# Set-up phase of the two-round GNN kernel: per-round pipelining of the weight fusion, later preparation of the second round's bias rows, and a deferred degree store

A Trainium2 kernel in raw Bass, reviewed for correctness before it was run.

## The reference

~~~python
import numpy as np
import jax
import jax.numpy as jnp
def _softmax(x, axis=-1):
    return jax.nn.softmax(x, axis=axis)
def _gelu(x):
    return jax.nn.gelu(x, approximate=True)
def _silu(x):
    return jax.nn.silu(x)
def _sigmoid(x):
    return jax.nn.sigmoid(x)
def _layernorm(x, axis=-1, eps=1e-05):
    m = jnp.mean(x, axis=axis, keepdims=True)
    v = jnp.var(x, axis=axis, keepdims=True)
    return (x - m) / jnp.sqrt(v + eps)
def _scatter_add(tgt, idx, src, axis=0):
    return tgt.at[idx].add(src)
def _segment_sum(src, seg, n):
    return jax.ops.segment_sum(src, seg, n)
kernel_name = 'mk_gnn_resnorm_d1_gnn_r64_f66c49'
def setup_inputs(seed: int=0):
    np.random.seed(seed)
    _w = jnp.asarray
    def _rec_inputs():
        import jax
        import jax.numpy as jnp
        _gk = jax.random.key(seed)
        x = -0.000202 + 1 * jax.random.normal(jax.random.fold_in(_gk, 1), (100000, 128), jnp.float32)
        src = jax.random.randint(jax.random.fold_in(_gk, 2), (25000,), 0, 100000, jnp.int32)
        dst = jax.random.randint(jax.random.fold_in(_gk, 3), (25000,), 0, 100000, jnp.int32)
        _o = jnp.argsort(dst, stable=True)
        src = src[_o]
        dst = dst[_o]
        return (x, src, dst)
    x, src, dst = _rec_inputs()
    def _L0_gnn_setup():
        import jax, jax.numpy as jnp
        import numpy as np
        N_NODES = 50000
        N_EDGES = 12500
        H = 128
        T = 2
        key = jax.random.key(seed)
        ks = jax.random.split(key, 8)
        s = 0.05
        return {'h': jax.random.normal(ks[0], (N_NODES, H), jnp.float32), 'edges': jax.random.randint(ks[1], (N_EDGES, 2), 0, N_NODES, jnp.int64), 'W_msg': jax.random.normal(ks[2], (T, 2 * H, 2 * H), jnp.float32) * s, 'b_msg': jax.random.normal(ks[3], (T, 2 * H), jnp.float32) * s, 'W_ih': jax.random.normal(ks[4], (T, 3 * H, 2 * H), jnp.float32) * s, 'W_hh': jax.random.normal(ks[5], (T, 3 * H, H), jnp.float32) * s, 'b_ih': jax.random.normal(ks[6], (T, 3 * H), jnp.float32) * s, 'b_hh': jax.random.normal(ks[7], (T, 3 * H), jnp.float32) * s}
    _L0_gnn_all = _L0_gnn_setup()
    _L0_gnn_in = {k: v for k, v in _L0_gnn_all.items() if k in ('W_msg', 'b_msg', 'W_ih', 'W_hh', 'b_ih', 'b_hh')}
    del _L0_gnn_all
    return {'x': x, 'src': src, 'dst': dst, 'L0_gnn_W_msg': _L0_gnn_in['W_msg'], 'L0_gnn_b_msg': _L0_gnn_in['b_msg'], 'L0_gnn_W_ih': _L0_gnn_in['W_ih'], 'L0_gnn_W_hh': _L0_gnn_in['W_hh'], 'L0_gnn_b_ih': _L0_gnn_in['b_ih'], 'L0_gnn_b_hh': _L0_gnn_in['b_hh']}
def reference(x, src, dst, L0_gnn_W_msg, L0_gnn_b_msg, L0_gnn_W_ih, L0_gnn_W_hh, L0_gnn_b_ih, L0_gnn_b_hh):
    import jax
    import jax.numpy as jnp
    def _L0_gnn_ref(h, edges, W_msg, b_msg, W_ih, W_hh, b_ih, b_hh):
        import jax, jax.numpy as jnp
        import numpy as np
        N_NODES = 50000
        N_EDGES = 12500
        H = 128
        T = 2
        n_nodes, hd = h.shape
        src, dst = (edges[:, 0], edges[:, 1])
        deg = jax.ops.segment_sum(jnp.ones(edges.shape[0], h.dtype), dst, num_segments=n_nodes)
        has_msg = (deg > 0)[:, None]
        for t in range(W_msg.shape[0]):
            m_in = jnp.concatenate([h[src], h[dst]], axis=-1)
            m = m_in @ W_msg[t].T + b_msg[t]
            agg = jax.ops.segment_sum(m, dst, num_segments=n_nodes)
            gi = agg @ W_ih[t].T + b_ih[t]
            gh = h @ W_hh[t].T + b_hh[t]
            ir, iz, inn = (gi[:, :hd], gi[:, hd:2 * hd], gi[:, 2 * hd:])
            hr, hz, hn = (gh[:, :hd], gh[:, hd:2 * hd], gh[:, 2 * hd:])
            r = jax.nn.sigmoid(ir + hr)
            z = jax.nn.sigmoid(iz + hz)
            n = jnp.tanh(inn + r * hn)
            h_new = (1.0 - z) * n + z * h
            h = jnp.where(has_msg, h_new, h)
        return h
    edge_index_t = jnp.stack([src, dst], axis=1)
    x = _layernorm(x + _L0_gnn_ref(x, edge_index_t, L0_gnn_W_msg, L0_gnn_b_msg, L0_gnn_W_ih, L0_gnn_W_hh, L0_gnn_b_ih, L0_gnn_b_hh), axis=-1)
    return x
_drawn_inputs = setup_inputs
def setup_inputs(seed=0):
    import zlib
    import numpy as np
    out = dict(_drawn_inputs(seed))
    spreads = {}
    factors = {'L0_gnn_b_msg': 6.613, 'L0_gnn_b_ih': 5.745, 'L0_gnn_b_hh': 8.0}
    for name, (base, spread) in spreads.items():
        noise = np.random.default_rng([zlib.crc32(name.encode()), seed]).standard_normal(out[name].shape)
        drawn = base * np.exp(spread * noise) if base else spread * noise
        out[name] = jnp.asarray(drawn.astype(out[name].dtype))
    for name, factor in factors.items():
        out[name] = (out[name] * factor).astype(out[name].dtype)
    return out
~~~

## The kernel before

This version passed the check below.

Parts that the change does not touch are left out, as marked.

~~~python
from contextlib import ExitStack
import concourse.bass as bass
from concourse import mybir
P = 128
TILES = 4
SLOTS = P * TILES
RING = 4
WIDE = 8
LAG = 5
SCT_LAG = 2
LN_ROWS = 16
ACT_ROWS = 14
SKIP = float(1 << 20)
EPS = 1e-5
F32 = mybir.dt.float32
BF16 = mybir.dt.bfloat16
F32R = mybir.dt.float32r
I32 = mybir.dt.int32
ALU = mybir.AluOpType
ACT = mybir.ActivationFunctionType
def build(nc, x, src, dst, W_msg, b_msg, W_ih, W_hh, b_ih, b_hh, out):
    N, H = x.shape
    E = src.shape[0]
    assert H == P and W_msg.shape[0] == 2
    NB = -(-E // SLOTS)
    NT = NB * TILES
    EP = NB * SLOTS
    LAST = NB - 1
    BODIES1 = LAST // RING
    BODIES = LAST // WIDE
    assert NB == BODIES1 * RING + 1 == BODIES * WIDE + 1
    HALF = BODIES1 // 2
    FIRST_B = HALF * RING
    assert HALF >= 2 and BODIES1 - HALF >= 3 and SCT_LAG <= RING
    LN_FULL = N // (P * LN_ROWS)
    LN_TAIL_P = (N - LN_FULL * P * LN_ROWS) // LN_ROWS
    assert LN_TAIL_P * LN_ROWS + LN_FULL * P * LN_ROWS == N and 0 < LN_TAIL_P < P
    assert LN_FULL == 2 * (LAST - FIRST_B) == LAST
    CHUNKS = 2 * FIRST_B
    COPY = N // (CHUNKS * 16) * 16
    COPY_REST = N - COPY * CHUNKS
    assert 0 < COPY_REST < COPY and COPY_REST % 16 == 0
    LN_STEPS = 14
    assert LN_STEPS < LN_ROWS
    GUESS = float(0x5f3759df - (1 << 30) - (1 << 22))
    PAIRS_UP_TO = 2 * (LAST - 2 - FIRST_B) + 1
    assert PAIRS_UP_TO == LAST - 3
    GATES = 4 * P
    ctx = ExitStack()
    with ctx:
        def sb(name, shape, dt=F32):
            return ctx.enter_context(nc.sbuf_tensor(name, shape, dt))
        def sem(name):
            return ctx.enter_context(nc.semaphore(name))
        def sems(name, n):
            return [sem(f"{name}{k}") for k in range(n)]
        dst_s = nc.dram_tensor("dst_s", [EP + 2], I32, kind="Internal").ap()
        src_s = nc.dram_tensor("src_s", [EP], I32, kind="Internal").ap()
        h_table = nc.dram_tensor("h_table", [N, P], F32, kind="Internal").ap()
        xd_spill = nc.dram_tensor("xd_spill", [NB, P, SLOTS], F32, kind="Internal").ap()
        rows_d = nc.dram_tensor("rows_d", [3, EP], BF16, kind="Internal").ap()
        deg_d = nc.dram_tensor("deg_d", [1, EP], F32, kind="Internal").ap()
# ... lines 63 to 76 left out
        WA = [sb("WA0", [P, 3 * P]), sb("WA1", [P, 3 * P], F32R)]
        WA_lo = sb("WA_lo", [P, 3 * P], F32R)
        WD = [sb(f"WD{t}", [P, 3 * P]) for t in range(2)]
        WH = [sb("WH0", [P, 3 * P]), sb("WH1", [P, 3 * P], F32R)]
        WH_lo = sb("WH_lo", [P, 3 * P], F32R)
        WB = [sb(f"WB{t}", [96, GATES], BF16) for t in range(2)]
# ... lines 83 to 87 left out
        psS = [ctx.enter_context(nc.psum_tensor(f"psS{k}", [P, SLOTS], F32)) for k in range(2)]
        psD = [ctx.enter_context(nc.psum_tensor(f"psD{k}", [P, SLOTS], F32)) for k in range(2)]
        psG = [ctx.enter_context(nc.psum_tensor(f"psG{k}", [P, 2, GATES], F32)) for k in range(2)]
        with ExitStack() as first:
            def sb_1(name, shape):
                return first.enter_context(nc.sbuf_tensor(name, shape, F32))
# ... lines 94 to 204 left out
        def known(b):
            return isinstance(b, int)
        def at_least(b, n):
            return not known(b) or b >= n
        def body(step, wide, i):
            for u in range(wide):
                step(i * wide + u, u, i)
        def bodies(eng, step, wide, first, n, peel_last=True):
            body(step, wide, first)
            with eng.Fori(first + 1, first + n - (1 if peel_last else 0)) as i:
# ... lines 215 to 224 left out
        def uses(R, u, i):
            return i * (R.wide // RING) + u // RING
        def stream(b, u, i, g):
            q = (b - FIRST_B) * 2 + g
            return q, (2 * u + g) % 4, (i - HALF) * 2 + u // 2
        def wait_apart(eng, semaphore, value):
            eng.wait_ge(semaphore, value)
            eng.sem_inc(sp_steps if eng.engine == mybir.EngineType.SP else pool_steps, 1)
        def cols(b):
            return bass.ds(b * SLOTS, SLOTS)
        def ln_rows(ap, s):
            if known(s) and s == LN_FULL:
                return ap[LN_FULL * P * LN_ROWS:N, :].rearrange("(p r) f -> p r f", r=LN_ROWS)
            return ap[bass.ds(s * (P * LN_ROWS), P * LN_ROWS), :].rearrange("(p r) f -> p r f", r=LN_ROWS)
        def ln_p(s):
            return LN_TAIL_P if known(s) and s == LN_FULL else P
        @block.sync
        def _(sp):
# ... lines 243 to 247 left out
            sp.dma_start(dst_s[0:1].rearrange("(a n) -> a n", a=1), pad_idx[:, 0:1]).then_inc(lists_in, 16)
            sp.dma_start(dst_s[1 + E:EP + 2].rearrange("(a n) -> a n", a=1),
                         pad_idx[:, 0:EP + 1 - E]).then_inc(lists_in, 16)
            sp.dma_start(src_s[E:EP].rearrange("(a n) -> a n", a=1),
                         pad_idx[:, P:P + EP - E]).then_inc(lists_in, 16)
            sp.wait_ge(lists_in, 80)
            for k, (a, o) in enumerate(((dst_s, 1), (dst_s, 2), (src_s, 0), (dst_s, 0))):
                sp.dma_start(raw_idx[k][:, 0:P],
                             a[o:o + P * P].rearrange("(t p) -> t p", p=P)).then_inc(idx_in, 16)
                sp.dma_start(raw_idx[k][0:NT - P, P:2 * P],
                             a[o + P * P:o + NT * P].rearrange("(t p) -> t p", p=P)).then_inc(idx_in, 16)
            for t in range(2):
                sp.dma_start(wmsg_sb[t], W_msg[t].rearrange("(c m) f -> m c f", c=2)).then_inc(w_in, 16)
                sp.dma_start(wih_sb[t], W_ih[t].rearrange("(g m) f -> m g f", g=3)).then_inc(w_in, 16)
                sp.dma_start(whh_sb[t], W_hh[t].rearrange("(g m) f -> m g f", g=3)).then_inc(w_in, 16)
                for c in range(2):
                    sp.dma_start(bm_col[t][:, c:c + 1],
                                 b_msg[t, c * P:(c + 1) * P].rearrange("(p a) -> p a", a=1)).then_inc(w_in, 16)
                sp.dma_start(bih_rep[t][64:96, :],
                             b_ih[t].rearrange("(a n) -> a n", a=1).broadcast_to([32, 3 * P])).then_inc(w_in, 16)
                sp.dma_start(bhh_rep[t][64:96, :],
                             b_hh[t].rearrange("(a n) -> a n", a=1).broadcast_to([32, 3 * P])).then_inc(w_in, 16)
            sp.wait_ge(deg_ready, 1)
            for k, t in enumerate((b_same, b_hi, b_lo)):
                sp.dma_start(rows_d[k, 0:P * P].rearrange("(t p) -> t p", p=P), t[:, 0:P]).then_inc(deg_out, 16)
                sp.dma_start(rows_d[k, P * P:EP].rearrange("(t p) -> t p", p=P),
                             t[0:NT - P, P:2 * P]).then_inc(deg_out, 16)
            sp.dma_start(deg_d[0, 0:P * P].rearrange("(t p) -> t p", p=P), f_deg[:, 0:P]).then_inc(deg_out, 16)
            sp.dma_start(deg_d[0, P * P:EP].rearrange("(t p) -> t p", p=P),
                         f_deg[0:NT - P, P:2 * P]).then_inc(deg_out, 16)
            sp.wait_ge(deg_out, 8 * 16)
            def rows_load(R, b, u):
                k = u % RING
                if at_least(b, RING):
                    sp.wait_ge(R.gated, 2 * (b - RING) + 2)
                sp.dma_start(same[k][:, :], rows_d[0:1, cols(b)].broadcast_to([P, SLOTS]))\
                  .then_inc(R.rows_in[k], 16)
                for r in (1, 2):
                    sp.dma_start(degl[k][32 * (r - 1):32 * (r - 1) + 3, :],
                                 rows_d[r:r + 1, cols(b)].broadcast_to([3, SLOTS])).then_inc(R.rows_in[k], 16)
                if R is R2:
                    sp.dma_start(deg_rep[k][:, :], deg_d[:, cols(b)].broadcast_to([P, SLOTS])).then_inc(R.rows_in[k], 16)
            def copy_chunks(b):
                for g in range(2):
# ... lines 292 to 312 left out
            def step_b(b, u, i):
                if not known(b) or b + 2 <= LAST:
                    rows_load(R1, b + 2, u + 2)
                spill(b, u, i)
                for g in range(2):
                    q, k, before = stream(b, u, i, g)
                    if at_least(b, FIRST_B + 1):
                        ln_store(q - 2, (k + 2) % 4)
                    if not known(q) or q + 2 <= LN_FULL:
                        ln_load(q + 2, (k + 2) % 4, before + (k >= 2))
            rows_load(R1, 0, 0)
            rows_load(R1, 1, 1)
            sp.dma_start(h_table[CHUNKS * COPY:N, :].rearrange("(a r) f -> a (r f)", a=16),
                         x[CHUNKS * COPY:N, :].rearrange("(a r) f -> a (r f)", a=16)).then_inc(rest_copied, 16)
            ln_load(0, 0, 0)
            ln_load(1, 1, 0)
            round_1(sp, step_a, step_b)
            sp.wait_ge(R1.updated, 2 * NB)
            for k in (1, 2):
                sp.wait_ge(ln_out[k], LN_FULL // 4 * 16)
            for u in range(RING):
                rows_load(R2, u, u)
            ln_store(LN_FULL, 0)
            for u in range(RING):
                sp.wait_ge(spilled[u], (BODIES1 + (u == 0)) * 16)
# ... lines 338 to 351 left out
        def _(pool):
# ... lines 353 to 426 left out
            for u in range(WIDE):
                pool.wait_ge(final_out[u], (BODIES + (u == 0)) * 16 * TILES)
        @block.tensor
        def _(pe):
            pe.wait_ge(consts, 2)
            pe.wait_ge(idx_f, 1)
            for k, f in enumerate((f_idx[2], f_node, f_out)):
                for c in range(2):
                    last = nc.tensor.transpose(psG[k % 2][:, k // 2, c * P:(c + 1) * P], f[:, c * P:(c + 1) * P],
                                               ident[:, :])
            last.then_inc(idx_t, 1)
            pe.wait_ge(ends_ready, 1)
            pe.wait_ge(idx_ready, 1)
            for k, f in enumerate((f_local, f_head)):
                for c in range(2):
                    last = nc.tensor.matmul(psS[0][0:1, (2 * k + c) * P:(2 * k + c + 1) * P],
                                            f[:, c * P + P - 1:c * P + P], ident[:, :], start=True, stop=True)
            last.then_inc(ends_row, 1)
            pe.wait_ge(carry_row, 1)
            for c in range(2):
                last = nc.tensor.matmul(psD[0][:, c:c + 1], carry[0:1, c * P:(c + 1) * P], ones_f[0:1, 0:1],
                                        start=True, stop=True)
            last.then_inc(carry_in, 1)
            pe.wait_ge(deg_ready, 1)
            pe.wait_ge(w_in, 2 * 7 * 16)
            pe.wait_ge(idx_ready, 1)
            for t in range(2):
                for c in range(2):
                    for o, g in enumerate((2, 0, 1)):
                        nc.tensor.transpose((psS if c == 0 else psD)[t][:, o * P:(o + 1) * P],
                                            wih_sb[t][:, g, c * P:(c + 1) * P], ident[:, :])
                for g in range(3):
                    last = nc.tensor.transpose(psG[t][:, 0, g * P:(g + 1) * P], whh_sb[t][:, g, :], ident[:, :])
            last.then_inc(w_t, 1)
            pe.wait_ge(w_tc, 1)
            pe.wait_ge(bm_ready, 1)
            for t in range(2):
                for c in range(2):
                    nc.tensor.matmul(psS[t][:, 0:3 * P], wmsg_sb[t][:, c, 0:P], wihT[t][:, c, :],
                                     start=(c == 0), stop=(c == 1))
                for c in range(2):
                    nc.tensor.matmul(psD[t][:, 0:3 * P], wmsg_sb[t][:, c, P:2 * P], wihT[t][:, c, :],
                                     start=(c == 0), stop=(c == 1))
                for c in range(2):
                    last = nc.tensor.matmul(psG[t][0:96, 1, 0:3 * P], bm_rep[t][:, c, :], wihT[t][:, c, :],
                                            start=(c == 0), stop=(c == 1))
            last.then_inc(w_c, 1)
            pe.wait_ge(w_ready, 1)
            def turn(R, b, u, i, dst_n):
                k, v = u % RING, u % 2
                pe.wait_ge(R.src_in[k], (uses(R, u, i) + 1) * 16 * TILES)
                pe.wait_ge(R.dst_in[k], (uses(R, u, i) + 1) * dst_n)
                if at_least(b, 2):
                    pe.wait_ge(R.scanned, b - 1)
                for t in range(TILES):
                    nc.tensor.transpose(psS[v][:, t * P:(t + 1) * P], srcbuf[k][:, t * P:(t + 1) * P], ident[:, :])
                for t in range(TILES):
                    last = nc.tensor.transpose(psD[v][:, t * P:(t + 1) * P], dstbuf[k][:, t * P:(t + 1) * P],
                                               ident[:, :])
                last.then_inc(R.turned, 1)
            def gates(R, w, b, u, i, groups=(0, 1)):
                v = u % 2
                pe.wait_ge(R.scanned, b + 1)
                pe.wait_ge(R.hT_ready, b + 1)
                if R is R2:
                    pe.wait_ge(a_hi_ready, b + 1)
                    pe.wait_ge(a_lo_ready, b + 1)
                pe.wait_ge(R.rows_in[u % RING], (uses(R, u, i) + 1) * (48 if R is R1 else 64))
                for g in groups:
                    q = 2 * b + g
                    if at_least(b, 1):
                        pe.wait_ge(R.npre_done, q - 1)
                    for t in range(2):
                        c = slice((2 * g + t) * P, (2 * g + t + 1) * P)
                        G = psG[g][:, t, :]
                        nc.tensor.matmul(G, degl[u % RING][:, c], WB[w][:, :], start=True, stop=False)
                        nc.tensor.matmul(G[:, 0:3 * P], dhT[v][:, c], WD[w][:, :], start=False, stop=False)
                        if R is R1:
                            nc.tensor.matmul(G[:, 0:3 * P], aT[v][:, c], WA[w][:, :], start=False, stop=False)
                            last = nc.tensor.matmul(G[:, P:4 * P], hT[v][:, c], WH[w][:, :], start=False, stop=True)
                        else:
                            h_hi = hT_hi[v]
                            nc.tensor.matmul(G[:, 0:3 * P], aT_hi[v][:, c], WA[w][:, :], start=False, stop=False)
                            nc.tensor.matmul(G[:, 0:3 * P], aT_hi[v][:, c], WA_lo[:, :], start=False, stop=False)
                            nc.tensor.matmul(G[:, 0:3 * P], aT_lo[v][:, c], WA[w][:, :], start=False, stop=False)
                            nc.tensor.matmul(G[:, P:4 * P], h_hi[:, c], WH[w][:, :], start=False, stop=False)
                            nc.tensor.matmul(G[:, P:4 * P], h_hi[:, c], WH_lo[:, :], start=False, stop=False)
                            last = nc.tensor.matmul(G[:, P:4 * P], hT_lo[v][:, c], WH[w][:, :], start=False, stop=True)
                    last.then_inc(R.gated, 1)
            def turn_next(R, b, u, i, dst_n):
                if not known(b) or b < LAST:
                    turn(R, b + 1, (u + 1) % R.wide, i + (u == R.wide - 1), dst_n)
            def step_a(b, u, i):
                turn_next(R1, b, u, i, 16 * TILES)
                gates(R1, 0, b, u, i)
            def step_b(b, u, i):
                gates(R1, 0, b, u, i, (0,))
                turn_next(R1, b, u, i, 16 * TILES)
                gates(R1, 0, b, u, i, (1,))
            turn(R1, 0, 0, 0, 16 * TILES)
            round_1(pe, step_a, step_b)
            def step_2(b, u, i):
                turn_next(R2, b, u, i, 1)
                gates(R2, 1, b, u, i)
            turn(R2, 0, 0, 0, 1)
            round_2(pe, step_2)
        @block.scalar
        def _(act):
            act.wait_ge(w_t, 1)
            for t in range(2):
                nc.scalar.activation(wihT[t][:, 0, :], psS[t][:, 0:3 * P], ACT.Copy)
                nc.scalar.activation(wihT[t][:, 1, :], psD[t][:, 0:3 * P], ACT.Copy)
                last = nc.scalar.activation(WH[t][:, :], psG[t][:, 0, 0:3 * P], ACT.Copy)
            last.then_inc(w_tc, 1)
            def evac(R, b, u):
                act.wait_ge(R.turned, b + 1)
                if at_least(b, 2):
                    act.wait_ge(R.gated, 2 * (b - 1))
                to = (hT if R is R1 else hT_hi)[u % 2]
                nc.scalar.activation(to[:, :], psD[u % 2][:, :], ACT.Copy).then_inc(R.hT_ready, 1)
            def a_high(b, u):
                act.wait_ge(R2.scan_a, b + 1)
                nc.scalar.activation(aT_hi[u % 2][:, :], aT[u % 2][:, :], ACT.Copy).then_inc(a_hi_ready, 1)
            def sigmoids(R, b, g):
                q = 2 * b + g
                act.wait_ge(R.gated, q + 1)
                if at_least(b, 1):
                    act.wait_ge(R.zd_done, q - 1)
                nc.scalar.activation(rz[g][:, :, :], psG[g][:, :, P:3 * P], ACT.Sigmoid).then_inc(R.rz_ready, 1)
            def tanhs(R, b, g):
                act.wait_ge(R.npre_done, 2 * b + g + 1)
                nc.scalar.activation(nn[g][:, :, :], npre[g][:, :, :], ACT.Tanh).then_inc(R.tanh_done, 1)
            def ln_apply(s, k, rows):
                act.wait_ge(ln_coef, s + 1)
                n, v = ln_p(s), k % 2
                for r in rows:
# ... lines 563 to 565 left out
            def stage_h1(q, k, before):
                act.wait_ge(R1.updated, 2 * q + 2)
                if at_least(q, 4):
                    act.wait_ge(scattered[k], before * 16 * TILES)
                nc.scalar.activation(sctbuf[k][:, :], h1[:, cols(q)], ACT.Copy).then_inc(h1_staged, 1)
            def step_a(b, u, i):
                if at_least(b, 1):
# ... lines 573 to 593 left out
            evac(R1, 0, 0)
            round_1(act, step_a, step_b)
            tanhs(R1, LAST, 1)
            stage_h1(LAST, 0, LAST // 4)
            def load_h(b, u):
                if at_least(b, RING):
                    act.wait_ge(R2.updated, 2 * (b - RING) + 2)
                nc.scalar.activation(dstbuf[u % RING][:, :], h1[:, cols(b)], ACT.Copy)\
                  .then_inc(R2.dst_in[u % RING], 1)
            def f_sqrt(b, v):
                act.wait_ge(f_w, b + 1)
                nc.scalar.activation(small[v][:, 4, 0:TILES], small[v][:, 3, 0:TILES], ACT.Sqrt,
                                     bias=eps_col[:, :], scale=0.25).then_inc(f_sd, 1)
            def f_apply(b, u, tiles):
                act.wait_ge(f_coef, b + 1)
                v = u % 2
                for t in tiles:
# ... lines 611 to 614 left out
            for u in range(RING):
                act.wait_ge(spilled[u], (BODIES1 + (u == 0)) * 16)
            for u in range(RING):
                load_h(u, u)
            for s in (LN_FULL - 1, LN_FULL):
                ln_apply(s, s % 4, range(ACT_ROWS))
            act.wait_ge(R1.gated, 2 * NB)
            evac(R2, 0, 0)
            for k in range(4):
                act.wait_ge(scattered[k], (LAST // 4 + (k == 0)) * 16 * TILES)
            a_high(0, 0)
            def step_2(b, u, i):
# ... lines 627 to 641 left out
                if at_least(b, 2):
                    f_apply(b - 2, (u - 2) % WIDE, (0, 1))
            round_2(act, step_2)
            tanhs(R2, LAST, 1)
            f_apply(LAST - 2, (LAST - 2) % WIDE, (2, 3))
# ... lines 647 to 650 left out
        def _(dve):
            links = [0]
            def link(ins):
                links[0] += 1
                ins.then_inc(prep_v, 1)
                dve.wait_ge(prep_v, links[0])
            for k in range(RING):
                nc.vector.memset(degl[k][0:64, :], 0.0)
                nc.vector.memset(degl[k][64:96, :], 1.0)
            last = nc.vector.memset(ones_f, 1.0)
            for k in range(2):
                nc.vector.memset(aT[k][:, SLOTS - 1:SLOTS], 0.0)
                nc.vector.memset(dhT[k][:, SLOTS - 1:SLOTS], 0.0)
            nc.vector.memset(carry[0:1, 0:1], 0.0)
            for k in range(4):
                nc.vector.memset(f_idx[k], 0.0)
            nc.vector.memset(f_same, 0.0)
            link(nc.vector.memset(f_out, 0.0))
            dve.wait_ge(idx_in, 8 * 16)
            for k in range(4):
                nc.vector.tensor_copy(f_idx[k][:, 0:P], raw_idx[k][:, 0:P])
                last = nc.vector.tensor_copy(f_idx[k][0:NT - P, P:2 * P], raw_idx[k][0:NT - P, P:2 * P])
            link(last)
            link(nc.vector.tensor_tensor(f_same, f_idx[0], f_idx[1], ALU.is_equal))
            nc.vector.tensor_tensor(f_prev, f_idx[0], f_idx[3], ALU.is_equal)
            for c in range(2):
                h = slice(c * P, (c + 1) * P)
                nc.vector.tensor_scalar(f_head[:, h], f_idx[0][:, h], f_idx[3][:, c * P:c * P + 1], None,
                                        ALU.is_equal)
            link(nc.vector.tensor_scalar(f_node, f_idx[0], 0.0, None, ALU.max))
            nc.vector.scalar_tensor_tensor(out=f_out, in0=f_same, scalar=SKIP, in1=f_node,
                                           op0=ALU.mult, op1=ALU.add).then_inc(idx_f, 1)
            dve.wait_ge(idx_t, 1)
            for k in range(3):
                last = nc.vector.tensor_copy(
                    idx_all[:, :, k, :], psG[k % 2][:, k // 2, 0:NT].rearrange("p (b t) -> p b t", t=TILES))
            link(last)
            def stage_idx(b, u, ready, scat=False):
                d, a = (stage_out, slice(2, 3)) if scat else (stage, slice(0, 2))
                nc.vector.tensor_copy(d[u][:, :].rearrange("p (b k t) -> p b k t", b=1, t=TILES),
                                      idx_all[:, bass.ds(b, 1), a, :]).then_inc(ready, 1)
            for u in range(RING):
                stage_idx(u, u, staged)
            for c in range(2):
                h = slice(c * P, (c + 1) * P)
                last = nc.vector.tensor_tensor_scan(f_local[:, h], f_prev[:, h], ones_f[:, h], 0.0,
                                                    ALU.mult, ALU.add)
            last.then_inc(ends_ready, 1)
            dve.wait_ge(consts, 3)
            link(nc.vector.tensor_tensor(sel[:, :], ident[:, 0:3], ident[:, 32:35], ALU.add))
            nc.vector.tensor_tensor(sel[:, :], sel[:, :], ident[:, 64:67], ALU.add).then_inc(idx_ready, 1)
            dve.wait_ge(ends_row, 1)
            link(nc.vector.tensor_copy(ends[0:1, :], psS[0][0:1, :]))
            nc.vector.tensor_tensor_scan(carry[0:1, 1:2 * P + 1], ends[0:1, 2 * P:4 * P], ends[0:1, 0:2 * P], 0.0,
                                         ALU.mult, ALU.add).then_inc(carry_row, 1)
            dve.wait_ge(carry_in, 1)
            link(nc.vector.tensor_copy(carry_col, psD[0][:, 0:2]))
            for c in range(2):
                h = slice(c * P, (c + 1) * P)
                last = nc.vector.scalar_tensor_tensor(out=f_deg[:, h], in0=f_head[:, h], scalar=carry_col[:, c:c + 1],
                                                      in1=f_local[:, h], op0=ALU.mult, op1=ALU.add)
            link(last)
            nc.vector.tensor_copy(b_same, f_prev)
            link(nc.vector.tensor_copy(b_hi, f_deg))
            nc.vector.tensor_tensor(b_lo, f_deg, b_hi, ALU.subtract).then_inc(deg_ready, 1)
            dve.wait_ge(w_in, 2 * 7 * 16)
            for t in range(2):
                for c in range(2):
                    last = nc.vector.tensor_copy(bm_rep[t][:, c, :], bm_col[t][:, c:c + 1].broadcast_to([P, 96]))
            last.then_inc(bm_ready, 1)
            dve.wait_ge(w_tc, 1)
            dve.wait_ge(idx_ready, 1)
            dve.wait_ge(w_c, 1)
            for t in range(2):
                nc.vector.tensor_copy(WA[t][:, :], psS[t][:, 0:3 * P])
                if t == 1:
                    nc.vector.tensor_tensor(WH_lo[:, :], psG[t][:, 0, 0:3 * P], WH[t][:, :].bitcast(F32), ALU.subtract)
                nc.vector.tensor_copy(WD[t][:, :], psD[t][:, 0:3 * P])
                B, bi, bh = bias_f[t], bih_rep[t], bhh_rep[t]
                nc.vector.tensor_copy(B[0:64, 0:3 * P], psG[t][0:64, 1, 0:3 * P])
                nc.vector.memset(B[0:64, 3 * P:4 * P], 0.0)
                nc.vector.tensor_copy(B[64:96, 0:P], bi[64:96, 2 * P:3 * P])
                nc.vector.tensor_tensor(B[64:96, P:3 * P], bi[64:96, 0:2 * P], bh[64:96, 0:2 * P], ALU.add)
                link(nc.vector.tensor_copy(B[64:96, 3 * P:4 * P], bh[64:96, 2 * P:3 * P]))
                if t == 1:
                    nc.vector.tensor_tensor(WA_lo[:, :], psS[t][:, 0:3 * P], WA[t][:, :].bitcast(F32), ALU.subtract)
                rem = B
                for k in range(3):
                    link(nc.vector.tensor_copy(part[t][k][0:96, :], rem[0:96, :]))
                    if k < 2:
                        link(nc.vector.tensor_tensor(rest[t][k][0:96, :], rem[0:96, :], part[t][k][0:96, :],
                                                     ALU.subtract))
                        rem = rest[t][k]
                link(nc.vector.tensor_scalar(pick[t][0][0:96, :], part[t][0][0:96, :], sel[0:96, 0:1], None, ALU.mult))
                link(nc.vector.scalar_tensor_tensor(out=pick[t][1][0:96, :], in0=part[t][1][0:96, :],
                                                    scalar=sel[0:96, 1:2], in1=pick[t][0][0:96, :],
                                                    op0=ALU.mult, op1=ALU.add))
                last = nc.vector.scalar_tensor_tensor(out=WB[t][:, :], in0=part[t][2][0:96, :],
                                                      scalar=sel[0:96, 2:3], in1=pick[t][1][0:96, :],
                                                      op0=ALU.mult, op1=ALU.add)
            last.then_inc(w_ready, 1)
            def scan_src(R, b, u, i):
                v = u % 2
                dve.wait_ge(R.rows_in[u % RING], (uses(R, u, i) + 1) * (48 if R is R1 else 64))
                dve.wait_ge(R.turned, b + 1)
                if at_least(b, 2):
                    dve.wait_ge(R.gated, 2 * (b - 1))
                if at_least(b, 1):
                    dve.wait_ge(R.scan_a, b)
                nc.vector.tensor_tensor_scan(aT[v][:, :], same[u % RING][:, :], psS[v][:, :],
                                             aT[1 - v][:, SLOTS - 1:SLOTS], ALU.mult, ALU.add).then_inc(R.scan_a, 1)
            def scan_dst(R, b, u):
                v = u % 2
                dve.wait_ge(R.hT_ready, b + 1)
                if R is R1:
                    if at_least(b, 1):
                        dve.wait_ge(R.scanned, b)
                    nc.vector.tensor_tensor_scan(dhT[v][:, :], same[u % RING][:, :], psD[v][:, :],
                                                 dhT[1 - v][:, SLOTS - 1:SLOTS], ALU.mult, ALU.add)\
                      .then_inc(R.scanned, 1)
                else:
                    nc.vector.tensor_tensor(dhT[v][:, :], deg_rep[u % RING][:, :], psD[v][:, :], ALU.mult)\
                      .then_inc(R.scanned, 1)
            def h_low(b, u):
                v = u % 2
                dve.wait_ge(R2.hT_ready, b + 1)
                nc.vector.tensor_tensor(hT_lo[v][:, :], psD[v][:, :], hT_hi[v][:, :].bitcast(F32),
                                        ALU.subtract)
            def a_low(b, u):
                v = u % 2
                dve.wait_ge(a_hi_ready, b + 1)
                nc.vector.tensor_tensor(aT_lo[v][:, :], aT[v][:, :], aT_hi[v][:, :].bitcast(F32), ALU.subtract)\
                  .then_inc(a_lo_ready, 1)
            def gate_hn(R, b, g):
                dve.wait_ge(R.rz_ready, 2 * b + g + 1)
                nc.vector.tensor_tensor(npre[g][:, :, :], rz[g][:, :, 0:P], psG[g][:, :, 3 * P:4 * P],
                                        ALU.mult).then_inc(R.rh_done, 1)
            def add_inn(R, b, g):
                dve.wait_ge(R.rh_done, 2 * b + g + 1)
                nc.vector.tensor_tensor(npre[g][:, :, :], npre[g][:, :, :], psG[g][:, :, 0:P],
                                        ALU.add).then_inc(R.npre_done, 1)
            def candidate(R, b, g):
                gate_hn(R, b, g)
                add_inn(R, b, g)
            def h_minus_n(R, b, u, g):
                h = dstbuf[u % RING][:, g * 2 * P:(g + 1) * 2 * P].rearrange("p (t f) -> p t f", t=2)
                dve.wait_ge(R.tanh_done, 2 * b + g + 1)
                nc.vector.tensor_tensor(dd[g][:, :, :], h, nn[g][:, :, :], ALU.subtract).then_inc(R.diff_done, 1)
            def times_z(R, b, g):
                dve.wait_ge(R.diff_done, 2 * b + g + 1)
# ... lines 801 to 811 left out
            def h1_group(b, g):
                return h1[:, bass.ds(b * SLOTS + g * 2 * P, 2 * P)].rearrange("p (t f) -> p t f", t=2)
            def ln_chain_step(s, k, c):
                n, S, T = ln_p(s), small[k % 2], st[k % 2]
                row = [S[0:n, j, :] for j in range(8)]
                if c == 0:
# ... lines 818 to 820 left out
                    nc.vector.tensor_tensor(row[0], T[0:n, :, 1], T[0:n, :, 4], ALU.add)
                    nc.vector.tensor_tensor(row[1], T[0:n, :, 1], T[0:n, :, 4], ALU.subtract)
                    last = nc.vector.tensor_tensor(row[2], T[0:n, :, 2], T[0:n, :, 5], ALU.add)
                else:
# ... lines 825 to 868 left out
            def sct_indices(q, k, before):
                if at_least(q, 4):
                    dve.wait_ge(scattered[k], before * 16 * TILES)
                stage_idx(q, k, sct_staged, scat=True)
            def step_a(b, u, i):
                next_indices(b, u, i)
# ... lines 875 to 881 left out
            def step_b(b, u, i):
# ... lines 883 to 885 left out
                for g in range(2):
# ... lines 887 to 896 left out
                        scan_dst(R1, b + 1, u + 1)
                    tail = (lambda: ln_stats(q, k, before, range(LN_STEPS, LN_ROWS))) if streams else None
                    if g == 0:
                        update(R1, b - 1, u - 1, 1, h1_group(b - 1, 1), tail)
                    else:
                        update(R1, b, u, 0, h1_group(b, 0), tail)
                    candidate(R1, b, g)
                    if streams and at_least(q, 1):
                        ln_apply(q - 1, (k - 1) % 4)
            dve.wait_ge(w_ready, 1)
            scan_src(R1, 0, 0, 0)
            scan_dst(R1, 0, 0)
            round_1(dve, step_a, step_b)
            update(R1, LAST, 0, 1, h1_group(LAST, 1))
            sct_indices(LAST, 0, LAST // 4)
            for u in range(RING):
                stage_idx(u, u, staged2)
            ln_stats(LN_FULL, 0, LN_FULL // 4, range(LN_ROWS))
            ln_apply(LN_FULL - 1, (LN_FULL - 1) % 4)
            for c in range(LN_STEPS):
                ln_chain_step(LN_FULL, 0, c)
            ln_apply(LN_FULL, 0)
            dve.wait_ge(R1.scanned, NB)
            for k in range(2):
                last = nc.vector.memset(aT[k][:, SLOTS - 1:SLOTS], 0.0)
            link(last)
            for u in range(RING):
                dve.wait_ge(scattered[u], (LAST // 4 + (u == 0)) * 16 * TILES)
# ... lines 925 to 944 left out
            def moments_1(b, v):
                S, T = small[v][:, :, 0:TILES], st[v][:, 0:TILES, :]
# ... lines 947 to 949 left out
                nc.vector.tensor_tensor(S[:, 0, :], T[:, :, 1], T[:, :, 4], ALU.add)
                nc.vector.tensor_tensor(S[:, 1, :], T[:, :, 1], T[:, :, 4], ALU.subtract)
                nc.vector.tensor_tensor(S[:, 2, :], T[:, :, 2], T[:, :, 5], ALU.add).then_inc(f_sum, 1)
            def moments_2(b, v):
                S = small[v][:, :, 0:TILES]
                dve.wait_ge(f_sum, 2 * b + 1)
                nc.vector.tensor_tensor(S[:, 1, :], S[:, 1, :], S[:, 1, :], ALU.mult).then_inc(f_sum, 1)
            def moments_3(b, v):
                S = small[v][:, :, 0:TILES]
# ... lines 959 to 964 left out
            def finish_2(b, v):
                S = small[v][:, :, 0:TILES]
# ... lines 967 to 969 left out
            def step_2(b, u, i):
# ... lines 971 to 976 left out
                if not known(i) or i > 0:
                    dve.wait_ge(final_out[u], i * 16 * TILES)
                stage_idx(b, u, out_staged, scat=True)
                if more:
                    scan_src(R2, b + 1, u + 1 if u + 1 < WIDE else 0, i + (u + 1 == WIDE))
# ... lines 982 to 1030 left out
_INS = ["x", "src", "dst", "L0_gnn_W_msg", "L0_gnn_b_msg", "L0_gnn_W_ih", "L0_gnn_W_hh", "L0_gnn_b_ih", "L0_gnn_b_hh"]
def kernel(**inputs):
# ... lines 1033 to 1038 left out
    for name in _INS:
        a = np.ascontiguousarray(inputs[name])
        arrays[f"in_{name}"] = a
        args.append(nc.dram_tensor(f"in_{name}", a.shape, mb.dt.from_np(a.dtype), kind="ExternalInput").ap())
    out = nc.dram_tensor("out_rows", arrays["in_x"].shape, mb.dt.float32, kind="ExternalOutput").ap()
# ... lines 1044 to 1047 left out
~~~

## The change

The change shortens the prologue so that round 1 starts sooner. Weight transposes and products are handled one round at a time, with round 0's transposes issued ahead of the carry exchange, which moves to the `psS[1]` and `psD[1]` banks. Round 1 needs only `WB[0]`, so `bias_rows(1)` runs after the first scans and the PE waits for it only before round 2. The degree rows, which only round 2 reads, are stored after the first two row loads instead of before them.

~~~diff
--- before.py
+++ after.py
@@ -271,12 +271,13 @@
             for k, t in enumerate((b_same, b_hi, b_lo)):
                 sp.dma_start(rows_d[k, 0:P * P].rearrange("(t p) -> t p", p=P), t[:, 0:P]).then_inc(deg_out, 16)
                 sp.dma_start(rows_d[k, P * P:EP].rearrange("(t p) -> t p", p=P),
                              t[0:NT - P, P:2 * P]).then_inc(deg_out, 16)
-            sp.dma_start(deg_d[0, 0:P * P].rearrange("(t p) -> t p", p=P), f_deg[:, 0:P]).then_inc(deg_out, 16)
-            sp.dma_start(deg_d[0, P * P:EP].rearrange("(t p) -> t p", p=P),
-                         f_deg[0:NT - P, P:2 * P]).then_inc(deg_out, 16)
-            sp.wait_ge(deg_out, 8 * 16)
+            sp.wait_ge(deg_out, 6 * 16)
+            def deg_store():
+                sp.dma_start(deg_d[0, 0:P * P].rearrange("(t p) -> t p", p=P), f_deg[:, 0:P]).then_inc(deg_out, 16)
+                sp.dma_start(deg_d[0, P * P:EP].rearrange("(t p) -> t p", p=P),
+                             f_deg[0:NT - P, P:2 * P]).then_inc(deg_out, 16)
             def rows_load(R, b, u):
                 k = u % RING
                 if at_least(b, RING):
                     sp.wait_ge(R.gated, 2 * (b - RING) + 2)
@@ -321,8 +322,10 @@
                     if not known(q) or q + 2 <= LN_FULL:
                         ln_load(q + 2, (k + 2) % 4, before + (k >= 2))
             rows_load(R1, 0, 0)
             rows_load(R1, 1, 1)
+            deg_store()
+            sp.wait_ge(deg_out, 8 * 16)
             sp.dma_start(h_table[CHUNKS * COPY:N, :].rearrange("(a r) f -> a (r f)", a=16),
                          x[CHUNKS * COPY:N, :].rearrange("(a r) f -> a (r f)", a=16)).then_inc(rest_copied, 16)
             ln_load(0, 0, 0)
             ln_load(1, 1, 0)
@@ -438,40 +441,43 @@
             pe.wait_ge(ends_ready, 1)
             pe.wait_ge(idx_ready, 1)
             for k, f in enumerate((f_local, f_head)):
                 for c in range(2):
-                    last = nc.tensor.matmul(psS[0][0:1, (2 * k + c) * P:(2 * k + c + 1) * P],
+                    last = nc.tensor.matmul(psS[1][0:1, (2 * k + c) * P:(2 * k + c + 1) * P],
                                             f[:, c * P + P - 1:c * P + P], ident[:, :], start=True, stop=True)
             last.then_inc(ends_row, 1)
-            pe.wait_ge(carry_row, 1)
-            for c in range(2):
-                last = nc.tensor.matmul(psD[0][:, c:c + 1], carry[0:1, c * P:(c + 1) * P], ones_f[0:1, 0:1],
-                                        start=True, stop=True)
-            last.then_inc(carry_in, 1)
-            pe.wait_ge(deg_ready, 1)
-            pe.wait_ge(w_in, 2 * 7 * 16)
-            pe.wait_ge(idx_ready, 1)
-            for t in range(2):
+            def turn_weights(t):
                 for c in range(2):
                     for o, g in enumerate((2, 0, 1)):
                         nc.tensor.transpose((psS if c == 0 else psD)[t][:, o * P:(o + 1) * P],
                                             wih_sb[t][:, g, c * P:(c + 1) * P], ident[:, :])
                 for g in range(3):
                     last = nc.tensor.transpose(psG[t][:, 0, g * P:(g + 1) * P], whh_sb[t][:, g, :], ident[:, :])
-            last.then_inc(w_t, 1)
-            pe.wait_ge(w_tc, 1)
-            pe.wait_ge(bm_ready, 1)
-            for t in range(2):
+                last.then_inc(w_t, 1)
+            def fuse(t):
+                pe.wait_ge(w_tc, t + 1)
                 for c in range(2):
                     nc.tensor.matmul(psS[t][:, 0:3 * P], wmsg_sb[t][:, c, 0:P], wihT[t][:, c, :],
                                      start=(c == 0), stop=(c == 1))
                 for c in range(2):
                     nc.tensor.matmul(psD[t][:, 0:3 * P], wmsg_sb[t][:, c, P:2 * P], wihT[t][:, c, :],
                                      start=(c == 0), stop=(c == 1))
+                pe.wait_ge(bm_ready, 1)
                 for c in range(2):
                     last = nc.tensor.matmul(psG[t][0:96, 1, 0:3 * P], bm_rep[t][:, c, :], wihT[t][:, c, :],
                                             start=(c == 0), stop=(c == 1))
-            last.then_inc(w_c, 1)
+                last.then_inc(w_c, 1)
+            pe.wait_ge(w_in, 2 * 7 * 16)
+            turn_weights(0)
+            pe.wait_ge(carry_row, 1)
+            for c in range(2):
+                last = nc.tensor.matmul(psD[1][:, c:c + 1], carry[0:1, c * P:(c + 1) * P], ones_f[0:1, 0:1],
+                                        start=True, stop=True)
+            last.then_inc(carry_in, 1)
+            fuse(0)
+            pe.wait_ge(deg_ready, 1)
+            turn_weights(1)
+            fuse(1)
             pe.wait_ge(w_ready, 1)
             def turn(R, b, u, i, dst_n):
                 k, v = u % RING, u % 2
                 pe.wait_ge(R.src_in[k], (uses(R, u, i) + 1) * 16 * TILES)
@@ -527,18 +533,18 @@
             round_1(pe, step_a, step_b)
             def step_2(b, u, i):
                 turn_next(R2, b, u, i, 1)
                 gates(R2, 1, b, u, i)
+            pe.wait_ge(w_ready, 2)
             turn(R2, 0, 0, 0, 1)
             round_2(pe, step_2)
         @block.scalar
         def _(act):
-            act.wait_ge(w_t, 1)
             for t in range(2):
+                act.wait_ge(w_t, t + 1)
                 nc.scalar.activation(wihT[t][:, 0, :], psS[t][:, 0:3 * P], ACT.Copy)
                 nc.scalar.activation(wihT[t][:, 1, :], psD[t][:, 0:3 * P], ACT.Copy)
-                last = nc.scalar.activation(WH[t][:, :], psG[t][:, 0, 0:3 * P], ACT.Copy)
-            last.then_inc(w_tc, 1)
+                nc.scalar.activation(WH[t][:, :], psG[t][:, 0, 0:3 * P], ACT.Copy).then_inc(w_tc, 1)
             def evac(R, b, u):
                 act.wait_ge(R.turned, b + 1)
                 if at_least(b, 2):
                     act.wait_ge(R.gated, 2 * (b - 1))
@@ -699,13 +705,13 @@
             dve.wait_ge(consts, 3)
             link(nc.vector.tensor_tensor(sel[:, :], ident[:, 0:3], ident[:, 32:35], ALU.add))
             nc.vector.tensor_tensor(sel[:, :], sel[:, :], ident[:, 64:67], ALU.add).then_inc(idx_ready, 1)
             dve.wait_ge(ends_row, 1)
-            link(nc.vector.tensor_copy(ends[0:1, :], psS[0][0:1, :]))
+            link(nc.vector.tensor_copy(ends[0:1, :], psS[1][0:1, :]))
             nc.vector.tensor_tensor_scan(carry[0:1, 1:2 * P + 1], ends[0:1, 2 * P:4 * P], ends[0:1, 0:2 * P], 0.0,
                                          ALU.mult, ALU.add).then_inc(carry_row, 1)
             dve.wait_ge(carry_in, 1)
-            link(nc.vector.tensor_copy(carry_col, psD[0][:, 0:2]))
+            link(nc.vector.tensor_copy(carry_col, psD[1][:, 0:2]))
             for c in range(2):
                 h = slice(c * P, (c + 1) * P)
                 last = nc.vector.scalar_tensor_tensor(out=f_deg[:, h], in0=f_head[:, h], scalar=carry_col[:, c:c + 1],
                                                       in1=f_local[:, h], op0=ALU.mult, op1=ALU.add)
@@ -717,24 +723,23 @@
             for t in range(2):
                 for c in range(2):
                     last = nc.vector.tensor_copy(bm_rep[t][:, c, :], bm_col[t][:, c:c + 1].broadcast_to([P, 96]))
             last.then_inc(bm_ready, 1)
-            dve.wait_ge(w_tc, 1)
-            dve.wait_ge(idx_ready, 1)
-            dve.wait_ge(w_c, 1)
-            for t in range(2):
-                nc.vector.tensor_copy(WA[t][:, :], psS[t][:, 0:3 * P])
+            def take_products(t):
+                dve.wait_ge(w_c, t + 1)
+                last = nc.vector.tensor_copy(WA[t][:, :], psS[t][:, 0:3 * P])
                 if t == 1:
                     nc.vector.tensor_tensor(WH_lo[:, :], psG[t][:, 0, 0:3 * P], WH[t][:, :].bitcast(F32), ALU.subtract)
+                    link(last)
+                    nc.vector.tensor_tensor(WA_lo[:, :], psS[t][:, 0:3 * P], WA[t][:, :].bitcast(F32), ALU.subtract)
                 nc.vector.tensor_copy(WD[t][:, :], psD[t][:, 0:3 * P])
+                return nc.vector.tensor_copy(bias_f[t][0:64, 0:3 * P], psG[t][0:64, 1, 0:3 * P])
+            def bias_rows(t):
                 B, bi, bh = bias_f[t], bih_rep[t], bhh_rep[t]
-                nc.vector.tensor_copy(B[0:64, 0:3 * P], psG[t][0:64, 1, 0:3 * P])
                 nc.vector.memset(B[0:64, 3 * P:4 * P], 0.0)
                 nc.vector.tensor_copy(B[64:96, 0:P], bi[64:96, 2 * P:3 * P])
                 nc.vector.tensor_tensor(B[64:96, P:3 * P], bi[64:96, 0:2 * P], bh[64:96, 0:2 * P], ALU.add)
                 link(nc.vector.tensor_copy(B[64:96, 3 * P:4 * P], bh[64:96, 2 * P:3 * P]))
-                if t == 1:
-                    nc.vector.tensor_tensor(WA_lo[:, :], psS[t][:, 0:3 * P], WA[t][:, :].bitcast(F32), ALU.subtract)
                 rem = B
                 for k in range(3):
                     link(nc.vector.tensor_copy(part[t][k][0:96, :], rem[0:96, :]))
                     if k < 2:
@@ -744,12 +749,14 @@
                 link(nc.vector.tensor_scalar(pick[t][0][0:96, :], part[t][0][0:96, :], sel[0:96, 0:1], None, ALU.mult))
                 link(nc.vector.scalar_tensor_tensor(out=pick[t][1][0:96, :], in0=part[t][1][0:96, :],
                                                     scalar=sel[0:96, 1:2], in1=pick[t][0][0:96, :],
                                                     op0=ALU.mult, op1=ALU.add))
-                last = nc.vector.scalar_tensor_tensor(out=WB[t][:, :], in0=part[t][2][0:96, :],
+                return nc.vector.scalar_tensor_tensor(out=WB[t][:, :], in0=part[t][2][0:96, :],
                                                       scalar=sel[0:96, 2:3], in1=pick[t][1][0:96, :],
                                                       op0=ALU.mult, op1=ALU.add)
-            last.then_inc(w_ready, 1)
+            take_products(0)
+            bias_rows(0)
+            take_products(1).then_inc(w_ready, 1)
             def scan_src(R, b, u, i):
                 v = u % 2
                 dve.wait_ge(R.rows_in[u % RING], (uses(R, u, i) + 1) * (48 if R is R1 else 64))
                 dve.wait_ge(R.turned, b + 1)
@@ -905,8 +912,9 @@
                         ln_apply(q - 1, (k - 1) % 4)
             dve.wait_ge(w_ready, 1)
             scan_src(R1, 0, 0, 0)
             scan_dst(R1, 0, 0)
+            bias_rows(1).then_inc(w_ready, 1)
             round_1(dve, step_a, step_b)
             update(R1, LAST, 0, 1, h1_group(LAST, 1))
             sct_indices(LAST, 0, LAST // 4)
             for u in range(RING):
~~~

## The check

The check is the build for the chip, then a run in the instruction-level simulator with its race detector on. The run must end, and the outputs must be finite and agree with the reference within bounds. The ways it can end:

A. it passes
B. a data race: two accesses to the same memory (SBUF, PSUM or DRAM) that nothing orders, a PSUM bank conflict among them
C. a semaphore race: a wait that different increments can meet, or an increment or clear that is not ordered with a wait and can change what the wait sees
D. deadlock or hang: instructions wait on each other for ever, whether the build finds the cycle, the simulator stops, or the run times out
E. NaN or inf turns up in an output or on the way
F. wrong values: finite, but they differ from the reference by more than the check allows
G. a read of memory that was never written or still holds another tile's data, or an access out of bounds
H. the build refuses the kernel: no space, an operand or instruction that the hardware rules do not allow, or a check of the builder such as low-precision accumulation
I. the chip stops the program with an error

## The review, before the run

**PSUM banks (safe).** Each `psS[k]` and `psD[k]` is one bank, and each `psG[k]` is two.
- `turn_weights(0)` overwrites `psG[0]`, which held index transposes. DVE copied those out and linked before the `sel` write that increments `idx_ready`, and PE has waited on `idx_ready`.
- The ends row now sits in `psS[1]` and the carry in `psD[1]`. Neither is touched by `turn_weights(0)` or `fuse(0)`.
- `turn_weights(1)` reuses both. `pe.wait_ge(carry_row, 1)` follows DVE's linked read of `psS[1]`. `pe.wait_ge(deg_ready, 1)` follows the linked `carry_col` copy from `psD[1]`.
- `fuse(t)` overwrites the transposes only after `pe.wait_ge(w_tc, t + 1)`, which is ACT's last read.
- `take_products(1)` ends with its last PSUM read, and that copy carries `w_ready`. PE's first `turn` and `gates` wait for it. `bias_rows(1)` reads no PSUM.

The PSUM page of the Trainium skill keeps different engines apart per bank and quadrant. DVE on index 0 overlaps PE and ACT only on index 1.

**Counts (safe).**
- `w_t`, `w_tc` and `w_c` each get two increments, and every visible wait is `t + 1`.
- `w_ready` gets two, both from DVE in order. PE and DVE wait for 1, and PE waits for 2 before `turn(R2, ...)`.
- `deg_out` has 6 × 16 = 96 before the first wait. The two later DMAs are issued after it and reach 128, so no foreign increment can meet the wait for 96.

**Removed DVE waits (safe).** `WH[1]` reaches DVE through ACT → `w_tc` 2 → `fuse(1)` → `w_c` 2. `sel` is covered through `idx_ready` → PE → `ends_row`, and by later links.

**Same-engine dependencies (safe).** The VectorE page of the Trainium skill says the drain does not make a same-engine read-after-write safe. `WA_lo` reads `WA[1]` after `link(last)`. There `last` is the `WA` copy, issued before `WH_lo`, so the increment lands on the right producer and `prep_v` stays in step. The chain in `bias_rows` keeps its links. `B[0:64, 0:3 * P]` precedes the link on `B[64:96, ...]`.

**Deadlock (safe).** `w_in` does not depend on `deg_ready`, because SP issues the weight loads first. PE sends `carry_in` before waiting for `bm_ready`, which DVE sends after the degrees. The links in `bias_rows(1)` depend only on DVE.

**Weights (safe).** Round 1 uses `WA[0]`, `WD[0]`, `WH[0]` and `WB[0]`. All are written before the first `w_ready` increment or before `w_tc` 1. `WB[1]` is guarded by 2. The arithmetic is unchanged.

**Least trusted place: storage shared with set-up buffers.** `f_deg`, `bias_f`, `part` and the rest are passed like views, and their allocation is not shown. `h1` alone takes 49 × 512 × 4 B ≈ 98 KiB per partition, so views into it are plausible.
- Under that layout, `bias_rows(1)` is safe against `h1` writes. DVE makes those later, after `npre_done` has gone through ACT and back.
- `deg_store()` now reads `f_deg` while round 1 may run on row slots 0 and 1. The wait for 128 still precedes `ln_load` and the row load for block 2. `h1` writes from block 2 on are therefore ordered through `rows_in`. At most columns 0 to 1023 of `h1` would be exposed.
- Seven [128, 256] tables, eight index tables and the weights compete for those columns, so `f_deg` lying there is unlikely.
- A view over `hT` or `rz` would race with ACT during `bias_rows(1)`. A `wihT[0]` sharing bytes with `f_head` or `f_local` would race because ACT now writes it before `deg_ready`. The visible set-up tables total roughly 19,000 fp32 columns against 25,088 in `h1`, so such sharing is not needed.

**Build.** No new shapes, dtypes or allocations appear.

Chances: A 77%, B 12%, C 2%, D 2%, E 1%, F 3%, G 1%, H 1%, I 1%.

Forecast: A

## The result

The version passed the check.

## Which parts matter

Each of these was run through the same check:

- the change without its part at lines 275 to 325 (from `sp.dma_start(deg_d[0, 0:P * P].rearrange("(t p) -> t p", p=P), f_deg[:`) of the kernel before: passed the check
- the change without its part at lines 470 to 531 (from `for c in range(2):`) of the kernel before: was refused by the build ("AssertionError: I-3262: 2 semaphore updates (ends_row, w_c) on one instruction; bass accepts 1. The compiler would reject w_c. Put w_c on a later instruction. /   line 1039, in kernel: build(nc, *args, out) /   line 432, in build: @block.tensor")

## Why

The pass rests on every bank and buffer that moved still having a semaphore between its old use and its new one.

**Carry exchange.** PE now issues `turn_weights(0)` right after the `ends_row` matmuls, with no wait for `carry_row` in between. This is safe because the ends row moved to `psS[1]` and the carry to `psD[1]`, while `turn_weights(0)` and `fuse(0)` write only index 0. Had the ends row stayed in `psS[0]`, the transposes would have overwritten it while DVE could still be copying it. A carry left in `psD[0]` would have landed on columns 0 and 1 of the weight transposes. Neither slip was run.

**Reuse of index 1.** `turn_weights(1)` comes after `pe.wait_ge(carry_row, 1)`, which follows DVE's linked read of `psS[1]`. It also comes after `pe.wait_ge(deg_ready, 1)`, which follows the linked `carry_col` copy. The second wait is a second cover: `fuse(0)` already waits for `bm_ready`, which DVE sends after `deg_ready`.

**Transposes against products.** `fuse(t)` overwrites `psS[t]` and `psD[t]`, which ACT reads, and `pe.wait_ge(w_tc, t + 1)` holds it until ACT's third copy for that round. A wait for 1 in both calls would let `fuse(1)` run into ACT's reads of index 1 (not run).

**Hand-over to round 1.** `take_products(1).then_inc(w_ready, 1)` puts the increment on DVE's last set-up read of PSUM. `WB[0]` is written earlier on the same engine. PE waits for 1 before `turn` reuses any bank.

**`WB[1]`.** `bias_rows(1)` touches no PSUM, and PE waits for `w_ready` 2 before round 2. That wait is also doubled: `gates` waits for `R2.scanned`, which DVE increments only after `bias_rows(1)` in its own order. Removing the wait for 2 alone need not break anything (not run).

**`WA_lo`.** It moved to within two instructions of the `WA[1]` copy it reads. `link(last)` puts the increment on that copy and waits for it. The returned `bias_f` copy is another instruction, so no instruction carries two increments.

**Degree store.** Six stores are issued before `sp.wait_ge(deg_out, 6 * 16)` and two after it, so only the six can meet 96. The wait for 128 still stands before anything reads `deg_d`. Leaving `8 * 16` at the first wait would have stopped SP before the two stores it waits for (not run).

**The runs with a part left out.** Without the degree-store part the kernel also passed, so that part neither supplies nor endangers correctness here. The run without lines 470 to 531 was refused by the build: "2 semaphore updates (ends_row, w_c) on one instruction". With that part gone, `turn_weights` and `fuse` are defined but never called. The old `last.then_inc(w_c, 1)` at block level then falls on the block's own `last`, the `ends_row` matmul. That shows the parts belong together and says nothing about any wait.

**Not settled.** The allocation of `f_deg`, `part`, `rest` and their neighbours is left out. The pass with the race detector on shows no conflict for this layout and shape, but not why the layout is free of one. No run removes a single wait, so which waits are strictly needed comes from reading alone.

## On a chip

No chip run is shown. The Trainium skill's page "PSUM — Partial Sum Buffer" says two engines on one bank and quadrant at once raise an error and spoil data, so the chip depends on the same `w_t`, `w_tc`, `w_c` and `w_ready` hand-overs under its own timing. Whether the earlier start saves time is shown nowhere.

## The review in hindsight

The forecast was right. The deciding step was following each bank index separately: the ends row and carry sit on index 1 while PE and ACT work on index 0, and every reuse has a wait. Checking that `link(last)` targets the `WA` copy closed the same-engine dependency of `WA_lo` on `WA[1]`.

The weak step was the storage question. "so such sharing is not needed" compares sizes, and room to spare does not show that buffers are apart. The allocation lines are left out, so the review could not close it by reading and rightly kept 12% on a race; the run closed it.

One smaller point: "`WB[1]` is guarded by 2" is true but incomplete. The `R.scanned` wait in `gates` gives the same order, so the place was safer than the review says. The `deg_ready` wait before `turn_weights(1)` is likewise doubled by `bm_ready` in `fuse(0)`.

## What to carry to other kernels

When set-up work is split into stages that overlap, list for each PSUM bank the last reader of the old stage and the first writer of the new one, and find the wait between them, since two engines on one bank and quadrant at the same time collide. When code moves into nested functions, check which instruction each reused name such as `last` still refers to. In the run without lines 470 to 531, an increment that fell on an earlier stage's matmul was refused by the build because that instruction already had one.
